# Rescheduling of the two-layer attention kernel: second-layer setup moved to the scalar engine, value projection, denominators and group statistics reordered across the engines

A Trainium2 kernel in raw Bass, reviewed for correctness before it was run.

## The reference

~~~python
import numpy as np
import jax
import jax.numpy as jnp
def _softmax(x, axis=-1):
    return jax.nn.softmax(x, axis=axis)
def _gelu(x):
    return jax.nn.gelu(x, approximate=True)
def _silu(x):
    return jax.nn.silu(x)
def _sigmoid(x):
    return jax.nn.sigmoid(x)
def _layernorm(x, axis=-1, eps=1e-05):
    m = jnp.mean(x, axis=axis, keepdims=True)
    v = jnp.var(x, axis=axis, keepdims=True)
    return (x - m) / jnp.sqrt(v + eps)
def _scatter_add(tgt, idx, src, axis=0):
    return tgt.at[idx].add(src)
def _segment_sum(src, seg, n):
    return jax.ops.segment_sum(src, seg, n)
kernel_name = 'mk_conv_seq_d2_conv_nchw128_r2_a7c1d2'
def setup_inputs(seed: int=0):
    np.random.seed(seed)
    _w = jnp.asarray
    def _rec_inputs():
        import jax
        import jax.numpy as jnp
        _gk = jax.random.key(seed)
        x = -0.0005207 + 1.001 * jax.random.normal(jax.random.fold_in(_gk, 1), (4, 64, 32, 32), jnp.float32)
        return x
    x = _rec_inputs()
    def _L0_conv_setup():
        import jax, jax.numpy as jnp
        import numpy as np
        EPS = 1e-05
        GROUPS = 32
        def group_norm(x, w, b):
            B, C, H, W = x.shape
            g = x.reshape(B, GROUPS, C // GROUPS, H, W)
            mean = g.mean(axis=(2, 3, 4), keepdims=True)
            var = g.var(axis=(2, 3, 4), keepdims=True)
            g = (g - mean) * jax.lax.rsqrt(var + EPS)
            g = g.reshape(B, C, H, W)
            return g * w[None, :, None, None] + b[None, :, None, None]
        key = jax.random.key(seed)
        ks = jax.random.split(key, 8)
        B, C, H, W = (4, 64, 32, 32)
        s = 1.0 / np.sqrt(C)
        return {'x': jax.random.normal(ks[0], (B, C, H, W), jnp.float32), 'norm_w': jax.random.normal(ks[1], (C,), jnp.float32), 'norm_b': jax.random.normal(ks[2], (C,), jnp.float32), 'Wq': jax.random.normal(ks[3], (C, C), jnp.float32) * s, 'bq': jnp.zeros((C,), jnp.float32), 'Wk': jax.random.normal(ks[4], (C, C), jnp.float32) * s, 'bk': jnp.zeros((C,), jnp.float32), 'Wv': jax.random.normal(ks[5], (C, C), jnp.float32) * s, 'bv': jnp.zeros((C,), jnp.float32), 'Wo': jax.random.normal(ks[6], (C, C), jnp.float32) * s, 'bo': jnp.zeros((C,), jnp.float32)}
    _L0_conv_all = _L0_conv_setup()
    _L0_conv_in = {k: v for k, v in _L0_conv_all.items() if k in ('norm_w', 'norm_b', 'Wq', 'bq', 'Wk', 'bk', 'Wv', 'bv', 'Wo', 'bo')}
    del _L0_conv_all
    def _L1_conv_setup():
        import jax, jax.numpy as jnp
        import numpy as np
        C = 64
        NUM_GROUPS = 32
        EPS = 1e-06
        def group_norm(x, gamma, beta):
            N, Cc, H, W = x.shape
            xg = x.reshape(N, NUM_GROUPS, -1)
            mean = xg.mean(axis=-1, keepdims=True)
            var = ((xg - mean) ** 2).mean(axis=-1, keepdims=True)
            xn = ((xg - mean) * jax.lax.rsqrt(var + EPS)).reshape(N, Cc, H, W)
            return xn * gamma[None, :, None, None] + beta[None, :, None, None]
        def conv1x1(x, w, b):
            return jnp.einsum('nchw,oc->nohw', x, w) + b[None, :, None, None]
        key = jax.random.key(seed)
        ks = jax.random.split(key, 11)
        s = 1.0 / np.sqrt(C)
        return {'x': jax.random.normal(ks[0], (4, C, 32, 32), dtype=jnp.float32), 'gamma': jnp.ones((C,), jnp.float32), 'beta': jnp.zeros((C,), jnp.float32), 'wq': jax.random.normal(ks[1], (C, C), jnp.float32) * s, 'bq': jnp.zeros((C,), jnp.float32), 'wk': jax.random.normal(ks[2], (C, C), jnp.float32) * s, 'bk': jnp.zeros((C,), jnp.float32), 'wv': jax.random.normal(ks[3], (C, C), jnp.float32) * s, 'bv': jnp.zeros((C,), jnp.float32), 'wo': jax.random.normal(ks[4], (C, C), jnp.float32) * s, 'bo': jnp.zeros((C,), jnp.float32)}
    _L1_conv_all = _L1_conv_setup()
    _L1_conv_in = {k: v for k, v in _L1_conv_all.items() if k in ('gamma', 'beta', 'wq', 'bq', 'wk', 'bk', 'wv', 'bv', 'wo', 'bo')}
    del _L1_conv_all
    return {'x': x, 'L0_conv_norm_w': _L0_conv_in['norm_w'], 'L0_conv_norm_b': _L0_conv_in['norm_b'], 'L0_conv_Wq': _L0_conv_in['Wq'], 'L0_conv_bq': _L0_conv_in['bq'], 'L0_conv_Wk': _L0_conv_in['Wk'], 'L0_conv_bk': _L0_conv_in['bk'], 'L0_conv_Wv': _L0_conv_in['Wv'], 'L0_conv_bv': _L0_conv_in['bv'], 'L0_conv_Wo': _L0_conv_in['Wo'], 'L0_conv_bo': _L0_conv_in['bo'], 'L1_conv_gamma': _L1_conv_in['gamma'], 'L1_conv_beta': _L1_conv_in['beta'], 'L1_conv_wq': _L1_conv_in['wq'], 'L1_conv_bq': _L1_conv_in['bq'], 'L1_conv_wk': _L1_conv_in['wk'], 'L1_conv_bk': _L1_conv_in['bk'], 'L1_conv_wv': _L1_conv_in['wv'], 'L1_conv_bv': _L1_conv_in['bv'], 'L1_conv_wo': _L1_conv_in['wo'], 'L1_conv_bo': _L1_conv_in['bo']}
def reference(x, L0_conv_norm_w, L0_conv_norm_b, L0_conv_Wq, L0_conv_bq, L0_conv_Wk, L0_conv_bk, L0_conv_Wv, L0_conv_bv, L0_conv_Wo, L0_conv_bo, L1_conv_gamma, L1_conv_beta, L1_conv_wq, L1_conv_bq, L1_conv_wk, L1_conv_bk, L1_conv_wv, L1_conv_bv, L1_conv_wo, L1_conv_bo):
    import jax
    import jax.numpy as jnp
    def _L0_conv_ref(x, norm_w, norm_b, Wq, bq, Wk, bk, Wv, bv, Wo, bo):
        import jax, jax.numpy as jnp
        import numpy as np
        EPS = 1e-05
        GROUPS = 32
        def group_norm(x, w, b):
            B, C, H, W = x.shape
            g = x.reshape(B, GROUPS, C // GROUPS, H, W)
            mean = g.mean(axis=(2, 3, 4), keepdims=True)
            var = g.var(axis=(2, 3, 4), keepdims=True)
            g = (g - mean) * jax.lax.rsqrt(var + EPS)
            g = g.reshape(B, C, H, W)
            return g * w[None, :, None, None] + b[None, :, None, None]
        B, C, H, W = x.shape
        h = group_norm(x, norm_w, norm_b)
        h = h.transpose(0, 2, 3, 1)
        q = jnp.einsum('bhwc,cd->bhwd', h, Wq) + bq
        k = jnp.einsum('bhwc,cd->bhwd', h, Wk) + bk
        v = jnp.einsum('bhwc,cd->bhwd', h, Wv) + bv
        N = H * W
        qf = q.reshape(B, N, C)
        kf = k.reshape(B, N, C)
        vf = v.reshape(B, N, C)
        scores = jnp.einsum('bnc,bmc->bnm', qf, kf) * C ** (-0.5)
        attn = jax.nn.softmax(scores, axis=-1)
        o = jnp.einsum('bnm,bmc->bnc', attn, vf)
        o = jnp.einsum('bnc,cd->bnd', o, Wo) + bo
        o = o.reshape(B, H, W, C).transpose(0, 3, 1, 2)
        return x + o
    def _L1_conv_ref(x, gamma, beta, wq, bq, wk, bk, wv, bv, wo, bo):
        import jax, jax.numpy as jnp
        import numpy as np
        C = 64
        NUM_GROUPS = 32
        EPS = 1e-06
        def group_norm(x, gamma, beta):
            N, Cc, H, W = x.shape
            xg = x.reshape(N, NUM_GROUPS, -1)
            mean = xg.mean(axis=-1, keepdims=True)
            var = ((xg - mean) ** 2).mean(axis=-1, keepdims=True)
            xn = ((xg - mean) * jax.lax.rsqrt(var + EPS)).reshape(N, Cc, H, W)
            return xn * gamma[None, :, None, None] + beta[None, :, None, None]
        def conv1x1(x, w, b):
            return jnp.einsum('nchw,oc->nohw', x, w) + b[None, :, None, None]
        N, Cc, H, W = x.shape
        L = H * W
        xn = group_norm(x, gamma, beta)
        q = conv1x1(xn, wq, bq).reshape(N, Cc, L)
        k = conv1x1(xn, wk, bk).reshape(N, Cc, L)
        v = conv1x1(xn, wv, bv).reshape(N, Cc, L)
        scale = 1.0 / jnp.sqrt(jnp.asarray(Cc, x.dtype))
        scores = jnp.einsum('ncl,ncm->nlm', q, k) * scale
        weights = jax.nn.softmax(scores, axis=-1)
        attn = jnp.einsum('nlm,ncm->ncl', weights, v).reshape(N, Cc, H, W)
        return x + conv1x1(attn, wo, bo)
    def _gn(v, G=32, eps=1e-05):
        B_, C_, H_, W_ = v.shape
        g = v.reshape(B_, G, C_ // G, H_, W_)
        m = jnp.mean(g, axis=(2, 3, 4), keepdims=True)
        s = jnp.var(g, axis=(2, 3, 4), keepdims=True)
        return ((g - m) / jnp.sqrt(s + eps)).reshape(v.shape)
    def _ln_c(v, eps=1e-06):
        m = jnp.mean(v, axis=1, keepdims=True)
        s = jnp.var(v, axis=1, keepdims=True)
        return (v - m) / jnp.sqrt(s + eps)
    def _ln_t(v, eps=1e-05):
        m = jnp.mean(v, axis=-1, keepdims=True)
        s = jnp.var(v, axis=-1, keepdims=True)
        return (v - m) / jnp.sqrt(s + eps)
    def _to_tokens(v):
        B_, C_, H_, W_ = v.shape
        return v.reshape(B_, C_, H_ * W_).transpose(0, 2, 1)
    def _from_tokens(t, like):
        B_, C_, H_, W_ = like.shape
        return t.transpose(0, 2, 1).reshape(B_, C_, H_, W_)
    x = _L0_conv_ref(x, L0_conv_norm_w, L0_conv_norm_b, L0_conv_Wq, L0_conv_bq, L0_conv_Wk, L0_conv_bk, L0_conv_Wv, L0_conv_bv, L0_conv_Wo, L0_conv_bo)
    x = _L1_conv_ref(x, L1_conv_gamma, L1_conv_beta, L1_conv_wq, L1_conv_bq, L1_conv_wk, L1_conv_bk, L1_conv_wv, L1_conv_bv, L1_conv_wo, L1_conv_bo)
    return x
_drawn_inputs = setup_inputs
def setup_inputs(seed=0):
    import zlib
    import numpy as np
    out = dict(_drawn_inputs(seed))
    spreads = {'L0_conv_bq': (0.0, 0.389),
     'L0_conv_bk': (0.0, 0.8),
     'L0_conv_bv': (0.0, 0.1),
     'L0_conv_bo': (0.0, 0.1),
     'L1_conv_gamma': (1.0, 0.2),
     'L1_conv_beta': (0.0, 0.1),
     'L1_conv_bq': (0.0, 0.8),
     'L1_conv_bk': (0.0, 0.8),
     'L1_conv_bv': (0.0, 0.1),
     'L1_conv_bo': (0.0, 0.1)}
    factors = {}
    for name, (base, spread) in spreads.items():
        noise = np.random.default_rng([zlib.crc32(name.encode()), seed]).standard_normal(out[name].shape)
        drawn = base * np.exp(spread * noise) if base else spread * noise
        out[name] = jnp.asarray(drawn.astype(out[name].dtype))
    for name, factor in factors.items():
        out[name] = (out[name] * factor).astype(out[name].dtype)
    return out
~~~

## The kernel before

This version passed the check below.

Parts that the change does not touch are left out, as marked.

~~~python
from contextlib import ExitStack
import concourse.bass as bass
from concourse import mybir
ALU = mybir.AluOpType
ACT = mybir.ActivationFunctionType
AX = mybir.AxisListType
F32 = mybir.dt.float32
F32R = mybir.dt.float32r
P = 128
C = P // 2
WA = WB = 0
WQ, WK = WA, WA + C
NORM_W, NORM_B, BIAS_QK = P, P + 1, P + 2
VAL_T = P + 3
OUT_W = VAL_T + P
BIAS_O, BIAS_V = OUT_W + P, OUT_W + P + 1
LAYER_COLS = OUT_W + P + 2
EPS = (1e-5, 1e-6)
HEAD = 2
LAYERS = 2
RING = 3
QUARTER = P // 4
NEIGHBOUR = [lane ^ 1 for lane in range(32)]
def attention_pair(nc, x, layer_params, consts, out):
    B, _, HALF = x.shape
    N = 2 * HALF
    TILES = N // P
    UNITS = LAYERS * B
    LAST = UNITS - 1
    SCALE = float(C) ** -0.5
    JS = HALF // P
    POOL_ADDS = TILES - 2
    TAIL_ADDS = (4, 2)
    with ExitStack() as ctx:
        def sb(name, shape, dt=F32):
            return ctx.enter_context(nc.sbuf_tensor(name, shape, dt))
        def psum(name, shape):
            return ctx.enter_context(nc.psum_tensor(name, shape, F32))
        def sem(name):
            return ctx.enter_context(nc.semaphore(name))
        xs = sb("xs", [P, (LAYERS + 1) * B * HALF])
        layer = [sb(f"layer{n}", [P, LAYER_COLS]) for n in range(LAYERS)]
        wvo = [sb(f"wvo{n}", [P, P]) for n in range(LAYERS)]
        out_const = [sb(f"out_const{n}", [P, 1]) for n in range(LAYERS)]
        bias_q = [sb(f"bias_q{n}", [P, 1]) for n in range(LAYERS)]
        bias_k = [sb(f"bias_k{n}", [P, 1]) for n in range(LAYERS)]
# ... lines 47 to 56 left out
        rstd = sb("rstd", [P, 1])
        gain = sb("gain", [P, UNITS])
        shift = sb("shift", [P, UNITS])
        h = sb("h", [P, HALF])
        q_hi = [sb(f"q_hi{b}", [P, HALF], F32R) for b in range(RING)]
# ... lines 62 to 77 left out
        rden = sb("rden", [P, HALF])
        ps_scores = [psum(f"ps_scores{b}", [P, N]) for b in range(2)]
        ps_max = psum("ps_max", [P, N])
        ps_attn = psum("ps_attn", [P, HALF])
        ps_misc = psum("ps_misc", [P, HALF])
        x_in = [sem(f"x_in{b}") for b in range(B)]
        params_in = [sem(f"params_in{n}") for n in range(LAYERS)]
        consts_in = sem("consts_in")
        ones_set = sem("ones_set")
        half_set = sem("half_set")
        ones_r_set = sem("ones_r_set")
        wvo_zero = sem("wvo_zero")
        rows_zero = sem("rows_zero")
        cols_zero = sem("cols_zero")
        pick_zero = sem("pick_zero")
        pick_set = sem("pick_set")
        biases_set = sem("biases_set")
        setup_mm = sem("setup_mm")
        setup_done = sem("setup_done")
        stat_step = sem("stat_step")
        var_ready = sem("var_ready")
        rstd_ready = sem("rstd_ready")
        gain_ready = sem("gain_ready")
        affine_ready = sem("affine_ready")
        h_ready = sem("h_ready")
        proj_mm = sem("proj_mm")
        q_hi_done = sem("q_hi_done")
        k_hi_done = sem("k_hi_done")
        q_full = sem("q_full")
        k_full = sem("k_full")
        q_lo_done = sem("q_lo_done")
        k_lo_done = sem("k_lo_done")
        first_k_hi = sem("first_k_hi")
        head_q_lo = sem("head_q_lo")
        head_k_lo = sem("head_k_lo")
        v_mm = sem("v_mm")
        v_copied = sem("v_copied")
        x_biased = sem("x_biased")
        hi_swapped = [sem(f"hi_swapped{b}") for b in range(RING)]
# ... lines 117 to 120 left out
        max_turned = sem("max_turned")
        max_staged = sem("max_staged")
        row_in = [sem(f"row_in{b}") for b in range(2)]
        scores_mm = sem("scores_mm")
# ... lines 125 to 132 left out
        attn_copied = sem("attn_copied")
        quarter_done = sem("quarter_done")
        rden_in = sem("rden_in")
        last_spread = sem("last_spread")
# ... lines 137 to 143 left out
        def slot(unit):
            return slice(unit * HALF, (unit + 1) * HALF)
        def halves():
            return (slice(0, HALF), slice(HALF, N))
        def ring_count(unit):
            return 32 * (unit // RING + 1)
        def last_row(unit):
            return 32 * (unit // 2) if unit % 2 == 0 else 32 * (unit // 2 + 1)
        def low_count(later, head, unit):
            return (head, unit + 1) if unit < HEAD else (later, unit + 1 - HEAD)
        def quarter(q):
            return slice(q * QUARTER, (q + 1) * QUARTER)
        HI, LO = slice(0, HALF), slice(HALF, N)
        HI_X, LO_X = slice(N, N + HALF), slice(N + HALF, 2 * N)
        EARLY = 4
# ... lines 159 to 166 left out
        def _(sp):
            for b in range(B):
                sp.dma_start(xs[:, slot(b)], x[b]).then_inc(x_in[b], 16)
            def swap_hi(u):
                t = keys[u % RING]
                sp.wait_ge(k_hi_done if u else first_k_hi, u if u else 1)
                sp.dma_start(t[0:C, HI_X].bitcast(F32), t[C:P, HI].bitcast(F32)).then_inc(hi_swapped[u % RING], 16)
                sp.dma_start(t[C:P, HI_X].bitcast(F32), t[0:C, HI].bitcast(F32)).then_inc(hi_swapped[u % RING], 16)
# ... lines 175 to 179 left out
            def place_rows(u):
                sp.wait_ge(max_staged, u + 1)
                if u == 1:
                    sp.wait_ge(rows_zero, 1)
# ... lines 184 to 186 left out
            def spread_rden(u):
                sp.wait_ge(quarter_done, 2 * u + 2)
                if u == LAST - 1:
                    sp.wait_ge(tail_normed, 1)
# ... lines 191 to 228 left out
        def _(pool):
            pool.memset(ones[:, :], 1.0).then_inc(ones_set, 1)
            pool.memset(minus_half[:, :], -0.5).then_inc(half_set, 1)
            for n in range(LAYERS):
                pool.memset(wvo[n][:, :], 0.0).then_inc(wvo_zero, 1)
            pool.memset(max_cols[:, :], 0.0).then_inc(cols_zero, 1)
            pool.memset(ones_r[:, :].bitcast(F32), 1.0).then_inc(ones_r_set, 1)
# ... lines 236 to 241 left out
            def low_parts(u):
# ... lines 243 to 246 left out
                if u:
                    pool.wait_ge(k_hi_done, u)
                else:
                    pool.wait_ge(first_k_hi, 1)
                pool.wait_ge(k_full, u + 1)
                pool.tensor_tensor(keys[u][:, LO], full_k[:, :], keys[u][:, HI].bitcast(F32),
                                   ALU.subtract).then_inc(head_k_lo, 1)
            def add(u, t):
                pool.wait_ge(exp_done, TILES * u + t + 1)
                if t == 2:
                    pool.wait_ge(first_added, u + 1)
                else:
                    pool.wait_ge(added, added_count(u, t - 1))
                total = prob_sum[u % 2]
# ... lines 261 to 269 left out
            def finish_last_half():
                a, at = attn[LAST % 2], (LAST + B) * HALF
                pool.wait_ge(x_biased, UNITS)
                pool.wait_ge(tail_normed, 3)
                pool.tensor_tensor(xs[:, at:at + HALF // 2], a[:, 0:HALF // 2],
                                   xs[:, LAST * HALF:LAST * HALF + HALF // 2], ALU.add).then_inc(last_half, 1)
            pool.wait_ge(pick_zero, 1)
            for q in range(4):
                pool.memset(pick[q * QUARTER:q * QUARTER + 1, q * C:(q + 1) * C], 1.0).then_inc(pick_set, 1)
            pool.wait_ge(pick_set, 4)
            pool.wait_ge(half_set, 1)
            root(0)
            pool.memset(q_row[1][:, :].bitcast(F32), 0.0).then_inc(rows_zero, 1)
            root(1)
            low_parts(0)
            low_parts(1)
            root(2)
            for w in range(UNITS):
                for t in range(2, 2 + pool_adds(w)):
                    add(w, t)
                    if t == 4 and 0 < w < LAST - 1:
                        finish(w - 1)
                    if t == 2 and w == 0:
                        root(3)
                    if t == 5 and B <= w + 3 < UNITS:
                        root(w + 3)
            finish_last_half()
        @block.scalar
        def _(act):
            act.dma_start(layer[0][:, :], layer_params[0]).then_inc(params_in[0], 16)
            act.dma_start(layer[1][:, :], layer_params[1]).then_inc(params_in[1], 16)
            act.dma_start(const_sb[:, :], consts).then_inc(consts_in, 16)
            act.wait_ge(half_set, 1)
            act.activation(warm[:, :], minus_half[:, :], ACT.Exp)
            def spread_biases(n):
                act.wait_ge(params_in[n], 16)
                for rows in (slice(0, C), slice(C, P)):
                    act.activation(bias_q[n][rows, :], layer[n][0:C, BIAS_QK:BIAS_QK + 1], ACT.Copy)
                    mm = act.activation(bias_k[n][rows, :], layer[n][C:P, BIAS_QK:BIAS_QK + 1], ACT.Copy)
                mm.then_inc(biases_set, 1)
            def apply_norm(u):
                act.wait_ge(affine_ready, u + 1)
                if u:
                    act.wait_ge(v_mm, u)
                act.activation(h[:, :], xs[:, slot(u)], ACT.Identity, bias=shift[:, u:u + 1],
                               scale=gain[:, u:u + 1]).then_inc(h_ready, 1)
            def high_q(u):
                act.wait_ge(biases_set, u // B + 1)
                act.wait_ge(proj_mm, u + 1)
                act.activation(q_hi[u % RING][:, :], ps_scores[0][:, HI], ACT.Identity,
                               bias=bias_q[u // B][:, :]).then_inc(q_hi_done, 1)
            def high_k(u):
                act.activation(keys[u % RING][:, HI], ps_scores[0][:, LO], ACT.Identity,
                               bias=bias_k[u // B][:, :]).then_inc(k_hi_done, 1)
            def whole_q(u):
                if u:
                    act.wait_ge(head_q_lo, u)
                act.activation(full_q[:, :], ps_scores[0][:, HI], ACT.Identity,
                               bias=bias_q[u // B][:, :]).then_inc(q_full, 1)
            def whole_k(u):
                if u:
                    act.wait_ge(head_k_lo, u)
                else:
                    act.wait_ge(first_k_hi, 1)
                act.activation(full_k[:, :], ps_scores[0][:, LO], ACT.Identity,
                               bias=bias_k[u // B][:, :]).then_inc(k_full, 1)
            def copy_v(u):
                act.wait_ge(v_mm, u + 1)
                act.activation(vals[u % RING][:, :], ps_misc[:, :], ACT.Copy).then_inc(v_copied, 1)
            def bias_x(u):
                act.wait_ge(setup_done, u // B + 1)
                act.wait_ge(h_ready, u + 1)
                act.activation(xs[:, slot(u)], xs[:, slot(u)], ACT.Identity,
                               bias=out_const[u // B][:, :]).then_inc(x_biased, 1)
            def stage_first(u):
                act.wait_ge(max_turned, u + 1)
                act.activation(q_row[u % 2][:, :], ps_misc[:, :], ACT.Copy).then_inc(max_staged, 1)
            def stage_max(u):
                if u > 1:
                    act.wait_ge(row_in[(u - 1) % 2], last_row(u - 1))
                act.wait_ge(max_turned, u + 1)
                act.activation(max_rows[:, :], ps_misc[0:TILES, 0:P], ACT.Copy).then_inc(max_staged, 1)
            def exp(u, t):
                act.wait_ge(scores_mm, TILES * u + t + 1)
                if u:
                    act.wait_ge(pv_mm, TILES * (u - 1) + t + 1)
                    if t < 2:
                        act.wait_ge(first_added, u)
                    elif t < 2 + pool_adds(u - 1):
                        act.wait_ge(added, added_count(u - 1, t))
                    else:
                        act.wait_ge(tail_paired, 1)
                act.activation(probs[t][:, :], scores_buffer(u, t)[:, :], ACT.Exp, scale=SCALE).then_inc(exp_done, 1)
            def copy_attn(u):
                act.wait_ge(pv_mm, TILES * (u + 1))
                if u >= 2:
                    if u < LAST:
                        act.wait_ge(final_done, u - 1)
                    else:
                        act.wait_ge(tail_final, 1)
                act.activation(attn[u % 2][:, :], ps_attn[:, :], ACT.Copy).then_inc(attn_copied, 1)
            def spread_rden(u):
                act.wait_ge(quarter_done, 2 * u + 2)
                if u:
                    act.wait_ge(normed, u)
# ... lines 375 to 377 left out
                                      quarter_rden[quarter(q), :]).then_inc(rden_in, 16)
            apply_norm(0)
            spread_biases(0)
            high_q(0)
            whole_q(0)
            whole_k(0)
            copy_v(0)
            apply_norm(1)
            bias_x(0)
            spread_biases(1)
            high_q(1)
            high_k(1)
            whole_q(1)
            whole_k(1)
            copy_v(1)
            bias_x(1)
            stage_first(0)
            for w in range(UNITS):
                prep = w + 2 < UNITS
                exp(w, 0)
                exp(w, 1)
                if prep:
                    apply_norm(w + 2)
                if 1 < w < LAST:
                    copy_attn(w - 1)
                exp(w, 2)
                if w == LAST:
                    copy_attn(w - 1)
                exp(w, 3)
                if prep:
                    high_q(w + 2)
                    high_k(w + 2)
                    bias_x(w + 2)
                if 0 < w < LAST:
                    spread_rden(w - 1)
                if prep:
                    copy_v(w + 2)
                exp(w, 4)
                exp(w, 5)
                if 0 < w < LAST:
                    stage_max(w + 1)
                exp(w, 6)
                exp(w, 7)
                if w == 0:
                    stage_max(1)
                    copy_attn(0)
            for c in range(2):
                act.wait_ge(last_spread, c + 1)
                if c == 0:
                    act.wait_ge(tail_normed, 2)
                act.activation(rden[:, :].rearrange("p (k n) -> p k n", k=2)[:, :, c * P:(c + 1) * P],
                               ps_max[:, c * HALF:c * HALF + 2 * P].rearrange("p (k n) -> p k n", k=2),
                               ACT.Copy).then_inc(last_rden, 1)
            at = (LAST + B) * HALF
            act.wait_ge(tail_final, 3)
            act.dma_start(out[B - 1, :, HALF // 2:HALF], xs[:, at + HALF // 2:at + HALF]).then_inc(stored, 16)
        @block.vector
        def _(dve):
            STEPS = 6
            def own_stats(u):
                if u >= B:
                    dve.wait_ge(final_done, u - B + 1)
                else:
                    dve.wait_ge(x_in[u], 16)
                dve.bn_stats(stats[:, 0:6], xs[:, slot(u)]).then_inc(stat_step, 1)
            def group_stats(u):
                base = STEPS * u
                dve.wait_ge(stat_step, base + 1)
# ... lines 446 to 455 left out
                dve.tensor_scalar(neg_mean[:, :], moments[:, 0:1], -1.0, None, ALU.mult).then_inc(stat_step, 1)
            def affine(u):
                base = STEPS * u
                p = layer[u // B]
                dve.wait_ge(params_in[u // B], 16)
                dve.wait_ge(rstd_ready, u + 1)
# ... lines 462 to 467 left out
            def high_k_first(u):
                dve.wait_ge(biases_set, 1)
                dve.wait_ge(proj_mm, u + 1)
                dve.tensor_scalar(keys[u % RING][:, HI], ps_scores[0][:, LO], bias_k[u // B][:, :], None,
                                  ALU.add).then_inc(first_k_hi, 1)
            def low_q(u):
                dve.wait_ge(q_hi_done, u + 1)
                dve.scalar_tensor_tensor(out=q_lo[u % RING][:, :], in0=ps_scores[0][:, HI],
                                         scalar=bias_q[u // B][:, :], in1=q_hi[u % RING][:, :].bitcast(F32),
                                         op0=ALU.add, op1=ALU.subtract).then_inc(q_lo_done, 1)
# ... lines 478 to 489 left out
            def join(u, joined):
# ... lines 491 to 493 left out
                dve.tensor_reduce(joined, part_max[u % 2][:, :].rearrange("p (t s) -> p t s", s=2),
                                  AX.X, ALU.min).then_inc(max_joined, 1)
            def first_add(u):
                dve.wait_ge(exp_done, TILES * u + 2)
                if u >= 2:
                    dve.wait_ge(den_mm, u - 1)
                dve.tensor_tensor(prob_sum[u % 2][:, :], probs[0][:, :], probs[1][:, :],
                                  ALU.add).then_inc(first_added, 1)
            def reciprocal(u, c):
                cols = slice(c * P, (c + 1) * P)
                if c == 0:
                    dve.wait_ge(den_mm, u + 1)
                    if u:
                        dve.wait_ge(rden_in, 128 * u)
                dve.reciprocal(quarter_rden[:, cols], ps_misc[:, cols]).then_inc(quarter_done, 1)
            def setup(n):
                dve.wait_ge(setup_mm, n + 1)
                dve.wait_ge(params_in[n], 16)
                dve.wait_ge(wvo_zero, n + 1)
                for half in range(2):
                    rows = slice(half * C, half * C + C)
                    dve.tensor_copy(wvo[n][rows, half * C:half * C + C], ps_attn[rows, 0:C])
                dve.tensor_scalar(out_const[n][:, :], ps_attn[:, C:C + 1],
                                  layer[n][:, BIAS_O:BIAS_O + 1], None, ALU.add).then_inc(setup_done, 1)
            def pair_tail(u):
                dve.wait_ge(exp_done, TILES * (u + 1))
# ... lines 520 to 526 left out
            def add_late(t):
                dve.wait_ge(exp_done, TILES * LAST + t + 1)
                if t == EARLY + 1:
                    dve.wait_ge(tail_added, 1)
                    first = probs[EARLY]
                else:
                    dve.wait_ge(late_added, t - EARLY - 1)
                    first = late_sum
# ... lines 535 to 543 left out
            def finish_last():
                a, at = attn[LAST % 2], (LAST + B) * HALF
                dve.wait_ge(last_rden, 2)
                dve.wait_ge(tail_final, 1)
                dve.wait_ge(pv_mm, TILES * UNITS)
                for c in range(2):
                    cols = slice(c * HALF // 2, (c + 1) * HALF // 2)
                    dve.tensor_tensor(a[:, cols], ps_attn[:, cols], rden[:, cols], ALU.mult).then_inc(tail_normed, 1)
                dve.wait_ge(tail_normed, 4)
                dve.wait_ge(x_biased, UNITS)
                dve.tensor_tensor(xs[:, at + HALF // 2:at + HALF], a[:, HALF // 2:HALF],
                                  xs[:, LAST * HALF + HALF // 2:(LAST + 1) * HALF], ALU.add).then_inc(tail_final, 1)
            own_stats(0)
            group_stats(0)
            affine(0)
            setup(0)
            own_stats(1)
            group_stats(1)
            high_k_first(0)
            affine(1)
            setup(1)
            part(0, 0, ps_max)
            part(0, 1, ps_scores[1])
            part(0, 2, ps_max)
            part(0, 3, ps_scores[1])
            part(0, 4, ps_max)
            part(0, 5, ps_scores[1])
            part(0, 6, ps_max)
            part(0, 7, ps_scores[1])
            dve.wait_ge(cols_zero, 1)
            join(0, max_cols[:, ::C])
            part(1, 0)
            own_stats(2)
            group_stats(2)
            part(1, 1)
            affine(2)
            first_add(0)
            part(1, 2)
            own_stats(3)
            group_stats(3)
            part(1, 3)
            low_q(2)
            low_k(2)
            part(1, 4)
            affine(3)
            part(1, 5)
            part(1, 6)
            part(1, 7)
            join(1, neg_max[:, :])
            part(2, 0)
            part(2, 1)
            for w in range(1, LAST):
                prep = w + 2 < UNITS
                if B <= w + 2 < UNITS:
                    own_stats(w + 2)
                    group_stats(w + 2)
                part(w + 1, 2)
                if B <= w + 2 < UNITS:
                    affine(w + 2)
                part(w + 1, 3)
                first_add(w)
                part(w + 1, 4)
                part(w + 1, 5)
                reciprocal(w - 1, 0)
                reciprocal(w - 1, 1)
                if prep:
                    low_q(w + 2)
                    low_k(w + 2)
                part(w + 1, 6)
                part(w + 1, 7)
                join(w + 1, neg_max[:, :])
                if prep:
                    part(w + 2, 0)
                    part(w + 2, 1)
            finish_tail(LAST - 2)
            pair_tail(LAST - 1)
            add_tail(LAST - 1)
            first_add(LAST)
            reciprocal(LAST - 1, 0)
            reciprocal(LAST - 1, 1)
            add_late(EARLY + 1)
            add_late(EARLY + 2)
            finish_tail(LAST - 1)
            reciprocal(LAST, 0)
            reciprocal(LAST, 1)
            finish_last()
        @block.tensor
        def _(pe):
            def keep_warm(times, ps=ps_attn):
                for _ in range(times):
                    pe.matmul(ps[0:C, 2 * P:2 * P + C], ones[:, :], ones[:, :], start=True, stop=True)
            def max_after(parts, u, m):
                pe.wait_ge(max_done, parts)
                partial_max(u, m)
            def project(u):
                p = layer[u // B]
                pe.wait_ge(h_ready, u + 1)
                first, second = slice(0, C), slice(C, P)
                q, k = ps_scores[0][:, HI], ps_scores[0][:, LO]
                pe.matmul(q[first, :], p[first, WQ:WQ + C], h[first, :], start=True, stop=True)
                pe.matmul(q[second, :], p[second, WQ:WQ + C], h[second, :], start=True, stop=True)
                pe.matmul(k[second, :], p[first, WK:WK + C], h[first, :], start=True, stop=True)
                pe.matmul(k[first, :], p[second, WK:WK + C], h[second, :], start=True, stop=True).then_inc(proj_mm, 1)
            def project_v(u):
                for j in range(JS):
                    cols = slice(j * P, (j + 1) * P)
                    mm = pe.matmul(ps_misc[:, cols], h[:, cols], wvo[u // B][:, :], start=True, stop=True)
                mm.then_inc(v_mm, 1)
            def partial_max(u, m, ps=ps_max):
                crossed, j = divmod(m, JS)
                q, k = q_hi[u % RING], keys[u % RING]
                if m == 0:
                    pe.wait_ge(q_hi_done, u + 1)
                    pe.wait_ge(k_hi_done if u else first_k_hi, u if u else 1)
                if m == JS:
                    pe.wait_ge(hi_swapped[u % RING], ring_count(u))
                tile, side = slice(j * P, (j + 1) * P), HI_X if crossed else HI
                pe.matmul(ps[:, HI], q[0:C, tile], k[0:C, side], start=True, stop=True)
                pe.matmul(ps[:, LO], q[C:P, tile], k[C:P, side], start=True, stop=True).then_inc(max_mm, 1)
            def turn_first(u):
                pe.wait_ge(max_joined, u + 1)
                for j in range(JS):
                    cols = slice(j * P, (j + 1) * P)
                    for n in range(2):
                        at = (n * JS + j) * C
                        mm = pe.matmul(ps_misc[n * C:(n + 1) * C, cols], max_cols[:, at:at + C], ident,
                                       start=True, stop=True)
                mm.then_inc(max_turned, 1)
            def turn_max(u):
                pe.wait_ge(max_joined, u + 1)
                pe.transpose(ps_misc[0:TILES, 0:P], neg_max[:, :], ident).then_inc(max_turned, 1)
            def scores(u, t):
                q, ql, k, row = q_hi[u % RING], q_lo[u % RING], keys[u % RING], q_row[u % 2]
                if t == 0:
# ... lines 678 to 680 left out
                if u == LAST and t == 2:
                    pe.wait_ge(max_done, TILES * UNITS)
                elif u == LAST and t > 2:
                    pe.wait_ge(exp_done, g - 2)
# ... lines 685 to 697 left out
                if t == 0:
                    if u:
                        pe.wait_ge(row_in[u % 2], last_row(u))
                    else:
                        pe.wait_ge(max_staged, 1)
                pe.matmul(left, ones_r[top, :], row[top, :], start=False, stop=True)
                pe.matmul(right, ones_r[low, :], row[low, :], start=False, stop=True).then_inc(scores_mm, 1)
            def values(u, t):
                if t == 0:
                    pe.wait_ge(v_copied, u + 1)
                    if u:
                        pe.wait_ge(attn_copied, u)
                pe.wait_ge(exp_done, TILES * u + t + 1)
                n, j = divmod(t, JS)
                v = vals[u % RING][:, j * P + n * C:j * P + n * C + C]
                for half, cols in enumerate(halves()):
                    mm = pe.matmul(ps_attn[half * C:(half + 1) * C, :], v, probs[t][:, cols],
                                   start=(t == 0), stop=(t == TILES - 1))
                mm.then_inc(pv_mm, 1)
            def quarter_sums(summed, start, stop):
# ... lines 718 to 720 left out
                return mm
            def denominators(u):
                if u == LAST - 1:
                    pe.wait_ge(tail_added, 1)
                else:
                    pe.wait_ge(added, POOL_ADDS * (u + 1))
                quarter_sums(prob_sum[u % 2], True, True).then_inc(den_mm, 1)
            def denominators_last():
                pe.wait_ge(quarter_done, 2 * LAST)
                pe.wait_ge(added, added_count(LAST, EARLY - 1))
                quarter_sums(prob_sum[LAST % 2], True, False)
                pe.wait_ge(late_added, TILES - EARLY - 2)
                quarter_sums(late_sum, False, False)
                pe.wait_ge(exp_done, TILES * UNITS)
                quarter_sums(probs[TILES - 1], False, True).then_inc(den_mm, 1)
            def spread_last(c):
                if c == 0:
                    pe.wait_ge(pick_set, 4)
                pe.wait_ge(quarter_done, 2 * LAST + c + 1)
                for k in range(2):
                    for n in range(2):
                        q = 2 * n + k
                        mm = pe.matmul(ps_max[n * C:(n + 1) * C, c * HALF + k * P:c * HALF + (k + 1) * P],
                                       pick[:, q * C:(q + 1) * C], quarter_rden[:, c * P:(c + 1) * P],
                                       start=True, stop=True)
                mm.then_inc(last_spread, 1)
            def setup(n):
                p = layer[n]
                pe.wait_ge(params_in[n], 16)
                pe.matmul(ps_attn[:, 0:C], p[0:C, VAL_T:VAL_T + P], p[0:C, OUT_W:OUT_W + C], start=True, stop=True)
                pe.matmul(ps_attn[:, C:C + 1], p[0:C, OUT_W:OUT_W + P], p[0:C, BIAS_V:BIAS_V + 1],
                          start=True, stop=True).then_inc(setup_mm, 1)
            pe.wait_ge(ones_set, 1)
            keep_warm(16, ps_scores[1])
            setup(0)
            keep_warm(8, ps_scores[1])
            project(0)
            pe.wait_ge(setup_done, 1)
            project_v(0)
            setup(1)
            partial_max(0, 0, ps_max)
            partial_max(0, 1, ps_scores[1])
            pe.wait_ge(setup_done, 2)
            for m in range(2, 5):
                keep_warm(4)
                pe.wait_ge(max_done, m - 1)
                partial_max(0, m, (ps_max, ps_scores[1])[m % 2])
            keep_warm(2)
            pe.wait_ge(q_full, 1)
            pe.wait_ge(k_full, 1)
            project(1)
            pe.wait_ge(max_done, 4)
            partial_max(0, 5, ps_scores[1])
            pe.wait_ge(v_copied, 1)
            project_v(1)
            pe.wait_ge(max_done, 5)
            partial_max(0, 6, ps_max)
            keep_warm(4)
            pe.wait_ge(max_done, 6)
            partial_max(0, 7, ps_scores[1])
            keep_warm(4)
            pe.wait_ge(consts_in, 16)
            pe.wait_ge(v_copied, 2)
            max_after(7, 1, 0)
            keep_warm(4)
            turn_first(0)
            pe.wait_ge(q_full, 2)
            pe.wait_ge(k_full, 2)
            pe.wait_ge(ones_r_set, 1)
            scores(0, 0)
            scores(0, 1)
            max_after(TILES + 1, 1, 1)
            scores(0, 2)
            scores(0, 3)
            max_after(TILES + 2, 1, 2)
            values(0, 0)
            values(0, 1)
            pe.wait_ge(exp_done, 3)
            project(2)
            max_after(TILES + 3, 1, 3)
            values(0, 2)
            max_after(TILES + 4, 1, 4)
            project_v(2)
            values(0, 3)
            pe.wait_ge(q_lo_done, 1)
            pe.wait_ge(k_lo_done, 1)
            max_after(TILES + 5, 1, 5)
            scores(0, 4)
            scores(0, 5)
            max_after(TILES + 6, 1, 6)
            scores(0, 6)
            scores(0, 7)
            max_after(TILES + 7, 1, 7)
            values(0, 4)
            values(0, 5)
            max_after(2 * TILES, 2, 0)
            pe.wait_ge(v_copied, 3)
            turn_max(1)
            values(0, 6)
            values(0, 7)
            max_after(2 * TILES + 1, 2, 1)
            for w in range(1, LAST):
                prep = w + 2 < UNITS
                def next_max(m):
                    if m < TILES:
                        max_after(TILES * (w + 1) + m, w + 1, m)
                    elif prep:
                        max_after(TILES * (w + 2) + m - TILES, w + 2, m - TILES)
                next_max(2)
                scores(w, 0)
                scores(w, 1)
                next_max(3)
                if w > 1:
                    values(w - 1, 6)
                    values(w - 1, 7)
                next_max(4)
                scores(w, 2)
                scores(w, 3)
                next_max(5)
                pe.wait_ge(max_staged, w + 1)
                denominators(w - 1)
                if prep:
                    pe.wait_ge(exp_done, TILES * w + 3)
                    project(w + 2)
                values(w, 0)
                values(w, 1)
                if prep:
                    pe.wait_ge(quarter_done, 2 * w)
                    project_v(w + 2)
                next_max(6)
                if prep:
                    pe.wait_ge(q_lo_done, w + 1)
                    pe.wait_ge(k_lo_done, w + 1)
                scores(w, 4)
                scores(w, 5)
                next_max(7)
                values(w, 2)
                values(w, 3)
                next_max(8)
                if prep:
                    pe.wait_ge(v_copied, w + 3)
                else:
                    pe.wait_ge(quarter_done, 2 * w)
                turn_max(w + 1)
                scores(w, 6)
                scores(w, 7)
                next_max(9)
                values(w, 4)
                values(w, 5)
            scores(LAST, 0)
            scores(LAST, 1)
            scores(LAST, 2)
            values(LAST - 1, 6)
            values(LAST - 1, 7)
            pe.wait_ge(max_staged, UNITS)
            denominators(LAST - 1)
            scores(LAST, 3)
            scores(LAST, 4)
            scores(LAST, 5)
            values(LAST, 0)
            values(LAST, 1)
            scores(LAST, 6)
            scores(LAST, 7)
            values(LAST, 2)
            values(LAST, 3)
# ... lines 886 to 892 left out
def pack_layer(np, wq, wk, bq, bk, v_rows, o_cols, bv, bo, norm_w, norm_b):
    C = wq.shape[0]
    p = np.zeros((P, LAYER_COLS), wq.dtype)
    for half, at in enumerate((WA, WB)):
        rows = slice(half * C, half * C + C)
        p[rows, at:at + C] = wq
        p[rows, at + C:at + P] = wk
        p[rows, NORM_W] = norm_w
        p[rows, NORM_B] = norm_b
        p[rows, BIAS_QK] = (bq, bk)[half]
        p[rows, BIAS_O] = bo
        p[0:C, VAL_T + half * C:VAL_T + half * C + C] = v_rows
        p[0:C, OUT_W + half * C:OUT_W + half * C + C] = o_cols
    p[0:C, BIAS_V] = bv
    return p
def kernel(**inputs):
# ... lines 909 to 913 left out
    B, C, H, W = x.shape
    half = H * W // 2
    xh = np.ascontiguousarray(x.reshape(B, C, 2, half).transpose(0, 2, 1, 3).reshape(B, 2 * C, half))
    g0 = lambda n: a["L0_conv_" + n]
    g1 = lambda n: a["L1_conv_" + n]
# ... lines 919 to 929 left out
    aps = [nc.dram_tensor(k, v.shape, F32, kind="ExternalInput").ap() for k, v in arrays.items()]
    out = nc.dram_tensor("out_dram", xh.shape, F32, kind="ExternalOutput").ap()
# ... lines 932 to 936 left out
~~~

## The change

The change takes work off the critical path of the prologue and the steady loop. The second layer's fused value/output weight is now formed later on the tensor engine and copied out by the scalar engine in `copy_setup`, signalled by the new semaphore `wvo_set`. In each trip the shared bank `ps_misc` is now used in the order denominators, max transpose, value projection, and `copy_v` moves to the following trip. Statistics, reciprocals, roots and finishing adds shift a few steps so that vector and pool work falls into slack.

~~~diff
--- before.py
+++ after.py
@@ -93,8 +93,9 @@
         pick_set = sem("pick_set")
         biases_set = sem("biases_set")
         setup_mm = sem("setup_mm")
         setup_done = sem("setup_done")
+        wvo_set = sem("wvo_set")
         stat_step = sem("stat_step")
         var_ready = sem("var_ready")
         rstd_ready = sem("rstd_ready")
         gain_ready = sem("gain_ready")
@@ -286,13 +287,13 @@
             root(2)
             for w in range(UNITS):
                 for t in range(2, 2 + pool_adds(w)):
                     add(w, t)
-                    if t == 4 and 0 < w < LAST - 1:
+                    if t == 5 and 0 < w < LAST - 1:
                         finish(w - 1)
-                    if t == 2 and w == 0:
+                    if t == 7 and w == 0:
                         root(3)
-                    if t == 5 and B <= w + 3 < UNITS:
+                    if t == 6 and B <= w + 3 < UNITS:
                         root(w + 3)
             finish_last_half()
         @block.scalar
         def _(act):
@@ -306,8 +307,16 @@
                 for rows in (slice(0, C), slice(C, P)):
                     act.activation(bias_q[n][rows, :], layer[n][0:C, BIAS_QK:BIAS_QK + 1], ACT.Copy)
                     mm = act.activation(bias_k[n][rows, :], layer[n][C:P, BIAS_QK:BIAS_QK + 1], ACT.Copy)
                 mm.then_inc(biases_set, 1)
+            def copy_setup(n):
+                act.wait_ge(setup_mm, n + 1)
+                act.wait_ge(wvo_zero, n + 1)
+                for half in range(2):
+                    rows = slice(half * C, half * C + C)
+                    act.activation(wvo[n][rows, half * C:half * C + C], ps_attn[rows, 0:C], ACT.Copy)
+                act.activation(out_const[n][:, :], ps_attn[:, C:C + 1], ACT.Identity,
+                               bias=layer[n][:, BIAS_O:BIAS_O + 1]).then_inc(wvo_set, 1)
             def apply_norm(u):
                 act.wait_ge(affine_ready, u + 1)
                 if u:
                     act.wait_ge(v_mm, u)
@@ -336,9 +345,12 @@
             def copy_v(u):
                 act.wait_ge(v_mm, u + 1)
                 act.activation(vals[u % RING][:, :], ps_misc[:, :], ACT.Copy).then_inc(v_copied, 1)
             def bias_x(u):
-                act.wait_ge(setup_done, u // B + 1)
+                if u < B:
+                    act.wait_ge(setup_done, 1)
+                else:
+                    act.wait_ge(wvo_set, 1)
                 act.wait_ge(h_ready, u + 1)
                 act.activation(xs[:, slot(u)], xs[:, slot(u)], ACT.Identity,
                                bias=out_const[u // B][:, :]).then_inc(x_biased, 1)
             def stage_first(u):
@@ -389,14 +401,17 @@
             high_k(1)
             whole_q(1)
             whole_k(1)
             copy_v(1)
+            copy_setup(1)
+            stage_first(0)
             bias_x(1)
-            stage_first(0)
             for w in range(UNITS):
                 prep = w + 2 < UNITS
                 exp(w, 0)
                 exp(w, 1)
+                if 0 < w < LAST:
+                    copy_v(w + 1)
                 if prep:
                     apply_norm(w + 2)
                 if 1 < w < LAST:
                     copy_attn(w - 1)
@@ -407,13 +422,11 @@
                 if prep:
                     high_q(w + 2)
                     high_k(w + 2)
                     bias_x(w + 2)
+                exp(w, 4)
                 if 0 < w < LAST:
                     spread_rden(w - 1)
-                if prep:
-                    copy_v(w + 2)
-                exp(w, 4)
                 exp(w, 5)
                 if 0 < w < LAST:
                     stage_max(w + 1)
                 exp(w, 6)
@@ -560,9 +573,8 @@
             own_stats(1)
             group_stats(1)
             high_k_first(0)
             affine(1)
-            setup(1)
             part(0, 0, ps_max)
             part(0, 1, ps_scores[1])
             part(0, 2, ps_max)
             part(0, 3, ps_scores[1])
@@ -578,20 +590,20 @@
             part(1, 1)
             affine(2)
             first_add(0)
             part(1, 2)
-            own_stats(3)
-            group_stats(3)
             part(1, 3)
             low_q(2)
             low_k(2)
             part(1, 4)
-            affine(3)
             part(1, 5)
+            own_stats(3)
             part(1, 6)
             part(1, 7)
             join(1, neg_max[:, :])
+            group_stats(3)
             part(2, 0)
+            affine(3)
             part(2, 1)
             for w in range(1, LAST):
                 prep = w + 2 < UNITS
                 if B <= w + 2 < UNITS:
@@ -603,13 +615,13 @@
                 part(w + 1, 3)
                 first_add(w)
                 part(w + 1, 4)
                 part(w + 1, 5)
-                reciprocal(w - 1, 0)
-                reciprocal(w - 1, 1)
                 if prep:
                     low_q(w + 2)
                     low_k(w + 2)
+                reciprocal(w - 1, 0)
+                reciprocal(w - 1, 1)
                 part(w + 1, 6)
                 part(w + 1, 7)
                 join(w + 1, neg_max[:, :])
                 if prep:
@@ -752,16 +764,14 @@
                           start=True, stop=True).then_inc(setup_mm, 1)
             pe.wait_ge(ones_set, 1)
             keep_warm(16, ps_scores[1])
             setup(0)
-            keep_warm(8, ps_scores[1])
+            keep_warm(12, ps_scores[1])
             project(0)
             pe.wait_ge(setup_done, 1)
             project_v(0)
-            setup(1)
             partial_max(0, 0, ps_max)
             partial_max(0, 1, ps_scores[1])
-            pe.wait_ge(setup_done, 2)
             for m in range(2, 5):
                 keep_warm(4)
                 pe.wait_ge(max_done, m - 1)
                 partial_max(0, m, (ps_max, ps_scores[1])[m % 2])
@@ -777,13 +787,12 @@
             partial_max(0, 6, ps_max)
             keep_warm(4)
             pe.wait_ge(max_done, 6)
             partial_max(0, 7, ps_scores[1])
-            keep_warm(4)
+            setup(1)
             pe.wait_ge(consts_in, 16)
             pe.wait_ge(v_copied, 2)
             max_after(7, 1, 0)
-            keep_warm(4)
             turn_first(0)
             pe.wait_ge(q_full, 2)
             pe.wait_ge(k_full, 2)
             pe.wait_ge(ones_r_set, 1)
@@ -792,16 +801,16 @@
             max_after(TILES + 1, 1, 1)
             scores(0, 2)
             scores(0, 3)
             max_after(TILES + 2, 1, 2)
+            pe.wait_ge(wvo_set, 1)
             values(0, 0)
             values(0, 1)
             pe.wait_ge(exp_done, 3)
             project(2)
             max_after(TILES + 3, 1, 3)
             values(0, 2)
             max_after(TILES + 4, 1, 4)
-            project_v(2)
             values(0, 3)
             pe.wait_ge(q_lo_done, 1)
             pe.wait_ge(k_lo_done, 1)
             max_after(TILES + 5, 1, 5)
@@ -813,41 +822,43 @@
             max_after(TILES + 7, 1, 7)
             values(0, 4)
             values(0, 5)
             max_after(2 * TILES, 2, 0)
-            pe.wait_ge(v_copied, 3)
             turn_max(1)
             values(0, 6)
             values(0, 7)
-            max_after(2 * TILES + 1, 2, 1)
+            project_v(2)
             for w in range(1, LAST):
                 prep = w + 2 < UNITS
                 def next_max(m):
                     if m < TILES:
                         max_after(TILES * (w + 1) + m, w + 1, m)
                     elif prep:
                         max_after(TILES * (w + 2) + m - TILES, w + 2, m - TILES)
-                next_max(2)
-                scores(w, 0)
-                scores(w, 1)
-                next_max(3)
-                if w > 1:
+                if w == 1:
+                    scores(w, 0)
+                    max_after(2 * TILES + 1, 2, 1)
+                    scores(w, 1)
+                    next_max(2)
+                    next_max(3)
+                else:
+                    next_max(2)
+                    scores(w, 0)
+                    scores(w, 1)
+                    next_max(3)
                     values(w - 1, 6)
                     values(w - 1, 7)
                 next_max(4)
                 scores(w, 2)
                 scores(w, 3)
                 next_max(5)
-                pe.wait_ge(max_staged, w + 1)
-                denominators(w - 1)
                 if prep:
                     pe.wait_ge(exp_done, TILES * w + 3)
                     project(w + 2)
                 values(w, 0)
                 values(w, 1)
-                if prep:
-                    pe.wait_ge(quarter_done, 2 * w)
-                    project_v(w + 2)
+                pe.wait_ge(v_copied, min(w + 2, UNITS))
+                denominators(w - 1)
                 next_max(6)
                 if prep:
                     pe.wait_ge(q_lo_done, w + 1)
                     pe.wait_ge(k_lo_done, w + 1)
@@ -855,19 +866,19 @@
                 scores(w, 5)
                 next_max(7)
                 values(w, 2)
                 values(w, 3)
+                pe.wait_ge(quarter_done, 2 * w)
+                turn_max(w + 1)
                 next_max(8)
-                if prep:
-                    pe.wait_ge(v_copied, w + 3)
-                else:
-                    pe.wait_ge(quarter_done, 2 * w)
-                turn_max(w + 1)
                 scores(w, 6)
                 scores(w, 7)
                 next_max(9)
                 values(w, 4)
                 values(w, 5)
+                if prep:
+                    pe.wait_ge(max_staged, w + 2)
+                    project_v(w + 2)
             scores(LAST, 0)
             scores(LAST, 1)
             scores(LAST, 2)
             values(LAST - 1, 6)
~~~

## The check

The check is the build for the chip, then a run in the instruction-level simulator with its race detector on. The run must end, and the outputs must be finite and agree with the reference within bounds. The ways it can end:

A. it passes
B. a data race: two accesses to the same memory (SBUF, PSUM or DRAM) that nothing orders, a PSUM bank conflict among them
C. a semaphore race: a wait that different increments can meet, or an increment or clear that is not ordered with a wait and can change what the wait sees
D. deadlock or hang: instructions wait on each other for ever, whether the build finds the cycle, the simulator stops, or the run times out
E. NaN or inf turns up in an output or on the way
F. wrong values: finite, but they differ from the reference by more than the check allows
G. a read of memory that was never written or still holds another tile's data, or an access out of bounds
H. the build refuses the kernel: no space, an operand or instruction that the hardware rules do not allow, or a check of the builder such as low-precision accumulation
I. the chip stops the program with an error

## The review, before the run

Constants: UNITS = 8, LAST = 7, TILES = 8, B = 4. PSUM is full, and `ps_misc` is one bank shared by value projection, max transpose and denominators. The new order reuses that bank differently, so it carries the most risk.

**`ps_misc`, steady loop (safe).**
- `project_v(w+2)` now ends trip w behind `pe.wait_ge(max_staged, w + 2)`. `stage_first(0)` makes 1 and `stage_max(w+1)` makes w+2, so the staged maxima have been read.
- `copy_v(w+2)` runs in ScalarE trip w+1. `denominators(w)` waits `v_copied` for min(w+3, 8), which is that copy.
- `turn_max` waits `quarter_done, 2 * w`, so the reciprocals have read the bank.
- At w = 6, `v_copied` 8 is `copy_v(7)`, which is reachable. After the loop, `max_staged, UNITS` guards `denominators(LAST - 1)`.

**`ps_misc`, entry to the loop (least trust).** The prologue now ends `turn_max(1)`, `values(0, 6)`, `values(0, 7)`, `project_v(2)`.
- `turn_max(1)` puts the maxima in `ps_misc[0:TILES, 0:P]`, and ScalarE reads them in `stage_max(1)`.
- `project_v(2)` overwrites `ps_misc[:, 0:P]` with its first matmul, and the function contains no wait.
- TensorE waits only for `exp_done` 7 and 8 between the two, inside `values`.
- In ScalarE trip 0 the order is `exp(w, 6)`, `exp(w, 7)`, then `if w == 0: stage_max(1)`. `exp_done` 8 is therefore raised by an instruction ahead of the read of `ps_misc`.
- The last `max_staged` value TensorE has seen is 1, from `scores(0, 0)`. Its next knowledge of value 2 comes through `row_in` in `scores(1, 0)`, after the overwrite.
- The old code placed `project_v(2)` before `turn_max(1)`, and waited `max_staged, w + 1` before `denominators(0)`. Both protections are gone here, and the loop's equivalent (`max_staged, 2`) is missing.

By timing, the small copy probably finishes while `values(0, 7)` streams its two 512-column matmuls, so the numbers may well come out right. Nothing orders the read and the write, however. It is also TensorE writing a bank and quadrant that ScalarE reads, which the Trainium skill's PSUM page says must be guarded by a semaphore. A race detector should report it.

**`ps_attn` (safe).** The remaining `keep_warm` calls on it precede `setup(1)`; the two later ones were removed. `copy_setup(1)` waits `setup_mm` 2, and `values(0, 0)` is behind `pe.wait_ge(wvo_set, 1)`.

**`wvo[1]`, `out_const[1]` (safe).** The zero fill is covered by `wvo_zero` 2, and `params_in[1]` was already waited in `spread_biases(1)`. TensorE has `wvo_set` long before `project_v(4)`. `bias_x` for u >= B waits `wvo_set`; `setup_done` now stops at 1, and no visible wait asks for 2.

**`h` and `vals` (safe).** `apply_norm(u)` waits `v_mm` u, so `project_v(u-1)` has read `h`. `copy_v(w+1)` reuses the ring slot of unit w-2, whose `values` are finished by the `pv_mm` wait in `exp(w, 1)`.

**Deadlock.**
- `copy_setup(1)` needs `setup(1)`, which needs `max_done` 6. The vector parts raise it, and nothing they need waits for `copy_setup(1)`.
- `root(3)` after `add(0, 7)` needs `group_stats(3)`, which follows `join(1)`. `affine(3)` waits for that root after `part(2, 0)`, and nothing before `exp(0, 7)` depends on it.
- `root(w+3)` at t = 6 follows `finish(w-1)` at t = 5, which `own_stats(w+3)` needs through `final_done`.
- `low_q` before `reciprocal` is fine: `project(w+2)` precedes `denominators(w-1)` on TensorE.
- In trip 1, `max_after(17, 2, 1)` needs only `part(2, 0)`. No cycle found.

**Stats.** The order own, group, affine per unit is unchanged, so the `stat_step` counts hold.

**Numerics, dtypes, space.** Same arithmetic, no new buffers; Copy and Identity from PSUM to fp32 SBUF are already used elsewhere.

Chances: A 9%, B 84%, C 2%, D 2%, E 0.5%, F 1.5%, G 0.5%, H 0.3%, I 0.2%.

Forecast: B.

## The result

The version failed with a data race.

~~~text
PsumBankConflict: PSUM bank conflict (core 0): Activation READ(ps_misc) and the earlier PE WRITE(ps_misc) both use PSUM bank 7, partitions 0-31, and nothing orders them: the earlier instruction is PE instruction #197 and engine Activation is only synchronized with PE instructions through #189. Two engines may not access one 2048-byte PSUM bank within the same 32-partition quadrant at the same time, reads included and whether or not their bytes overlap (here partitions 0-127 on PE and 0-7 on Activation): the bank is one single-ported RAM per partition and the hardware does not arbitrate. On trn2 the NEFF runs to completion and NRT reports TRAINIUM_NC_ERROR_TYPE_PSUM_COLLISION (NRT_EXEC_COMPLETED_WITH_ERR, code 1004), a colliding read can return corrupted data and a colliding Activation or DVE write is mostly dropped; measured for every pairing of a PE write, an Activation read or write and a DVE read or write in one block, clean across quadrants and across banks. Order the two with a semaphore wait, or put them on different banks. (neuron-cc's scheduler fences such pairs, in a pass concourse does not run; Tile serializes the accesses to each PSUM bank.)
Prior Instruction I-1518 :  PE Matmult out=[dt.float32@ps_misc_set+384:[[512, 128], [1, 128]]] in=[dt.float32@wvo0_set:[[128, 128], [1, 128]], dt.float32@h_set+384:[[512, 128], [1, 128]]] start_tensor_calc=True stop_tensor_calc=True tile_size=(128, 128) tile_position=(0, 0)  update:S[v_mm]++1
Current Instruction I-471 : ACT Activation wait:S[max_turned]>=2 out=[dt.float32r@max_rows_set:[[128, 8], [1, 128]]] in=[dt.float32@ps_misc_set:[[512, 8], [1, 128]], 0, 1, 0] func=ActivationFunctionType.Copy  update:S[max_staged]++1
~~~

## The repair

A later version passed the same check. Against the failing version:

~~~diff
--- before.py
+++ after.py
@@ -610,24 +610,24 @@
                     own_stats(w + 2)
                     group_stats(w + 2)
                 part(w + 1, 2)
                 if B <= w + 2 < UNITS:
                     affine(w + 2)
                 part(w + 1, 3)
                 first_add(w)
                 part(w + 1, 4)
                 part(w + 1, 5)
+                reciprocal(w - 1, 0)
                 if prep:
                     low_q(w + 2)
                     low_k(w + 2)
-                reciprocal(w - 1, 0)
+                part(w + 1, 6)
                 reciprocal(w - 1, 1)
-                part(w + 1, 6)
                 part(w + 1, 7)
                 join(w + 1, neg_max[:, :])
                 if prep:
                     part(w + 2, 0)
                     part(w + 2, 1)
             finish_tail(LAST - 2)
             pair_tail(LAST - 1)
             add_tail(LAST - 1)
             first_add(LAST)
@@ -820,18 +820,19 @@
             scores(0, 6)
             scores(0, 7)
             max_after(TILES + 7, 1, 7)
             values(0, 4)
             values(0, 5)
             max_after(2 * TILES, 2, 0)
             turn_max(1)
             values(0, 6)
             values(0, 7)
+            pe.wait_ge(max_staged, 2)
             project_v(2)
             for w in range(1, LAST):
                 prep = w + 2 < UNITS
                 def next_max(m):
                     if m < TILES:
                         max_after(TILES * (w + 1) + m, w + 1, m)
                     elif prep:
                         max_after(TILES * (w + 2) + m - TILES, w + 2, m - TILES)
                 if w == 1:
@@ -845,25 +846,25 @@
                     scores(w, 0)
                     scores(w, 1)
                     next_max(3)
                     values(w - 1, 6)
                     values(w - 1, 7)
                 next_max(4)
                 scores(w, 2)
                 scores(w, 3)
                 next_max(5)
+                pe.wait_ge(v_copied, min(w + 2, UNITS))
+                denominators(w - 1)
                 if prep:
                     pe.wait_ge(exp_done, TILES * w + 3)
                     project(w + 2)
                 values(w, 0)
                 values(w, 1)
-                pe.wait_ge(v_copied, min(w + 2, UNITS))
-                denominators(w - 1)
                 next_max(6)
                 if prep:
                     pe.wait_ge(q_lo_done, w + 1)
                     pe.wait_ge(k_lo_done, w + 1)
                 scores(w, 4)
                 scores(w, 5)
                 next_max(7)
                 values(w, 2)
                 values(w, 3)
~~~

## Which parts matter

Each of these was run through the same check:

- only the part of the repair at lines 619 to 619 (from `if prep:`) of the failing version: failed with a data race, as before
- only the part of the repair at lines 622 to 624 (from `reciprocal(w - 1, 0)`) of the failing version: failed with a data race, as before
- only the part of the repair at lines 829 to 829 (from `project_v(2)`) of the failing version: passed the check
- only the part of the repair at lines 854 to 854 (from `if prep:`) of the failing version: failed with a data race, as before
- only the part of the repair at lines 859 to 860 (from `pe.wait_ge(v_copied, min(w + 2, UNITS))`) of the failing version: failed with a data race, as before

## Why

**The fault.** The prologue on the tensor engine now ends with these lines:

- `turn_max(1)`
- `values(0, 6)`
- `values(0, 7)`
- `project_v(2)`

`turn_max(1)` transposes the maxima of unit 1 into `ps_misc[0:TILES, 0:P]` and raises `max_turned` to 2. The scalar engine fetches them in `stage_max(1)`, which copies `ps_misc[0:TILES, 0:P]` to `max_rows` and raises `max_staged` to 2. `project_v(2)` then overwrites all of `ps_misc`, and nothing makes it wait for that copy.

The only waits between the transpose and `project_v(2)` are those inside `values`, for `exp_done` 7 and 8. In the scalar engine's trip 0, `exp(w, 7)` precedes `stage_max(1)`. `exp_done` 8 is therefore raised by an instruction ahead of the copy and says nothing about it. The tensor engine first learns of the second staging through `row_in` in `scores(1, 0)`, after the overwrite.

**The message.** The Activation instruction reads `[[512, 8], [1, 128]]` of `ps_misc` and waits for `max_turned` 2. That is `stage_max(1)`.

The PE instruction writes `ps_misc_set+384` from `wvo0` and the `h` columns at 384, and raises `v_mm`. That is the last of the four matmuls of `project_v(2)`. `project_v(3)` has the same operands but sits behind a wait for `max_staged` 3.

The numbers fit. From #189 to #197 there are eight steps: four matmuls of `values(0, 6)` and `values(0, 7)`, and four of `project_v(2)`. So #189 is the transpose, the last PE instruction the copy waits for. This count assumes that stand-alone waits are not numbered.

The two instructions named share a bank but no bytes, since one uses columns 384 to 511 and the other 0 to 127. The first matmul of `project_v(2)` does write columns 0 to 127 on all partitions, so the maxima themselves are exposed.

**How it came in.** In the version before, `project_v(2)` stood ahead of `turn_max(1)`, with `pe.wait_ge(v_copied, 3)` between them. The next writer, `denominators(0)`, waited for `max_staged` 2. The change reversed the order of the two writers. It gave the loop's `project_v(w + 2)` a wait for `max_staged, w + 2`, but not the copy of that call in the prologue.

**The repair.** The line that matters is `pe.wait_ge(max_staged, 2)` ahead of `project_v(2)`. Run alone, it passed the check. It is a cure: `max_staged` reaches 2 only when the copy has completed, because `stage_first(0)` gives the first increment and `stage_max(1)` the second.

It closes no cycle. `stage_max(1)` needs `max_turned` 2 and what stands ahead of it on the scalar engine, among it the eight exponentials of unit 0 and the work of `high_q(2)`, and the tensor engine issues its part of what these need before the new wait.

The other parts have nothing to do with the fault. They move `reciprocal` and `part(w + 1, 6)` on the vector engine, and move `denominators(w - 1)` with its `v_copied` wait earlier in the trip. Each part run alone still failed with a data race.

**Not settled.** No output comparison was shown for the failing version, so whether its numbers were also wrong is unknown. The tool calls the PE write the earlier instruction, but no times are printed.

## On a chip

Yes, if the two accesses overlap in time: the Trainium skill's page "PSUM — Partial Sum Buffer" reports that a TensorE write and a ScalarE read on one bank and quadrant raise `PSUM_COLLISION`, end with status 1004 and mostly return wrong data to the reader. By the code, even without an overlap in time, a copy that came late would read value projections in place of the maxima. Whether the timing on a chip would bring either about is not shown.

## The review in hindsight

The review named the exact pair, `project_v(2)` against `stage_max(1)`, and chose the right letter.

The deciding step was to ask what `exp_done` 8 proves. The review set it against the scalar engine's order, `exp(w, 7)` and then `stage_max(1)`, and saw that the signal comes from an instruction ahead of the copy. It also listed what the tensor engine knew of `max_staged` at that point, and named the missing `max_staged, 2`, which is the one line that passed alone.

One remark is weak: "the small copy probably finishes while `values(0, 7)` streams its two 512-column matmuls". No timing was worked out for it, and the tool calls the matmul "the earlier instruction" of the two. The forecast did not rest on that remark.

## What to carry to other kernels

When a change reverses two writers of a shared PSUM bank, find each reader of the bank between the two and check that the second writer is ordered after that reader's completion, for example by a wait on that reader's own completion semaphore. A semaphore raised by an earlier instruction on the reader's engine, as `exp_done` is here, does not cover a later read on that engine. When a guard is added to a call inside a loop, look for the same call unrolled in the prologue and check that it has the guard too.
